# A change to a kernel

A Trainium2 kernel in raw Bass. Each change is traced through the code before it is run; then its result is given, and at the end why.

## The inputs

From the reference program:

~~~python
kernel_name = 'mk_adaln_attn_ffn_d1_seqx_r4_9fc849'
~~~

The reference program's inputs, by name, type and shape:

~~~text
x: float32 [8, 512, 256]
itok_B_0_7: int32 [8]
L0_cond_weight: float32 [8, 256, 256]
L0_cond_bias: float32 [8, 256]
L0_attn_W_Q: float32 [256, 256]
L0_attn_W_K: float32 [256, 256]
L0_attn_W_V: float32 [256, 256]
L0_attn_W_o: float32 [256, 256]
L0_cond2_wi: float32 [1024, 256]
L0_cond2_wo: float32 [256, 1024]
L0_cond2_common_wi_a: float32 [16, 256]
L0_cond2_common_wi_b: float32 [1024, 16]
L0_cond2_common_wo_a: float32 [16, 1024]
L0_cond2_common_wo_b: float32 [256, 16]
L0_cond2_experts_wi_a: float32 [8, 16, 256]
L0_cond2_experts_wi_b: float32 [8, 1024, 16]
L0_cond2_experts_wo_a: float32 [8, 16, 1024]
L0_cond2_experts_wo_b: float32 [8, 256, 16]
L0_ffn_w1: float32 [8, 256, 512]
L0_ffn_b1: float32 [8, 512]
L0_ffn_w2: float32 [8, 512, 512]
L0_ffn_b2: float32 [8, 512]
L0_ffn_w3: float32 [8, 512, 256]
L0_ffn_b3: float32 [8, 256]
L0_ffn_gate_w: float32 [256, 8]
L0_ffn_gate_b: float32 [8]
~~~

## The kernel

This version passes the check below. Parts that the changes do not touch are left out, as marked.

~~~python
from contextlib import ExitStack
import concourse.bass as bass
from concourse import mybir
F32 = mybir.dt.float32
F32R = mybir.dt.float32r
BF16 = mybir.dt.bfloat16
I32 = mybir.dt.int32
U32 = mybir.dt.uint32
ALU = mybir.AluOpType
ACT = mybir.ActivationFunctionType
AX = mybir.AxisListType
P = 128
B, S, D = 8, 512, 256
KD = D // P
TB = S // P
HEADS, DH = 16, 16
STRIP = 64
HC = HEADS * STRIP // P
PART = 32
F = 1024
KF = F // P
R = 16
# ... lines 23 to 29 stand in the diff
NT = B * TB
ROW = D + NE
# ... lines 32 to 40 left out
W_PIECE = 512
# ... lines 42 to 44 left out
PV_BANK = 6
PAIRS = HEADS // 2
QUADS = PAIRS // 2
# ... lines 48 to 52 left out
M_ROW = 32
MM_COLS = P + 2 * TB
M_LAG, ST_LAG, PV_LAG, NORM_LAG, SCALE_LAG = 4, 5, 12, 20, 21
STEPS = NORM_LAG + 2 + 6 * (QUADS - 2)
# ... lines 57 to 63 left out
            every(step - SCALE_LAG, 4 * CHUNKS, KD))
PT_SLOTS = 6
# ... lines 66 to 104 stand in the diff
    def take(name, kind):
        bank = rings[kind][turn[kind] % len(rings[kind])]
        turn[kind] += 1
        plan[name] = (bank, uses[bank])
        uses[bank] += 1
    for name in opening(attends, feeds):
        take(name, "linear")
    for step in range(STEPS):
        score, late, m, quad, norm, scale = work_at(step) if attends else (None,) * 6
# ... lines 114 to 119 left out
        if norm is not None:
            take(("nn", norm), "score")
        if scale is not None:
# ... lines 123 to 133 stand in the diff
    end_plan, end_uses = psum_plan(True, True, False)
    last_plan, last_uses = psum_plan(False, True, False)
    def __init__(self, b):
        first, end, last = (isinstance(b, int) and b == i for i in (0, B - 1, B))
        self.n = b
        self.b = None if last else b
        self.p = None if first else b - 1
        self.leads = not end and not last
        self.plan = (Round.first_plan if first else Round.end_plan if end else Round.last_plan if last
                     else Round.full_plan)
        self.opening = opening(not last, not first)
    def fillers(self, step):
        return fillers_at(step, self.b is not None, self.p is not None, self.leads)
    def start(self, i, more=0):
        if isinstance(self.n, int) and self.n == 0:
            return more
        if isinstance(self.n, int) and self.n == B:
            return Round.total(i) - Round.last_uses[i] + more
        return self.n * Round.full_uses[i] + (Round.first_uses[i] - Round.full_uses[i] + more)
    @staticmethod
    def total(i):
        return Round.first_uses[i] + (B - 2) * Round.full_uses[i] + Round.end_uses[i] + Round.last_uses[i]
def build_kernel(nc, xT, x_cond_w, x_cond_b, itok, wq, wk, wv, wo, wi_t, wo_t, lora_at, lora_wb, lora_ao, lora_bo,
# ... lines 157 to 162 left out
    part_a = ExitStack()
    with outer:
        def sb(name, shape, dt, ctx=outer):
            return ctx.enter_context(nc.sbuf_tensor(name, shape, dt))
        def sem(name):
            return outer.enter_context(nc.semaphore(name))
        bank = [outer.enter_context(nc.psum_tensor(f"bank{i}", [P, 512], F32)) for i in range(8)]
# ... lines 170 to 176 left out
        with attn:
# ... lines 178 to 183 left out
            cond_low = sb("cond_low", [P, KD, S], F32R, attn)
        with ExitStack() as weights:
# ... lines 186 to 192 stand in the diff
        wc_sb = sb("wc_sb", [P, KD, D], F32, part_a)
        bc_sb = sb("bc_sb", [P, KD], F32, part_a)
# ... lines 195 to 213 left out
        x_high = sb("x_high", [P, KD, S], F32R, part_a)
# ... lines 215 to 217 left out
        x_low = sb("x_low", [P, KD, S], F32R, part_a)
        wi_high = sb("wi_high", [P, KD, F], F32R, part_a)
        with ExitStack() as shared:
            wi_raw = sb("wi_raw", [P, KD, F], F32, shared)
        wi_low = sb("wi_low", [P, KD, F], F32R, part_a)
        wf_high = sb("wf_high", [P, KF, D], F32R, part_a)
# ... lines 224 to 232 stand in the diff
        with ExitStack() as shared:
            ao_raw = sb("ao_raw", [COPIES * RANK, F], F32, shared)
        ao = sb("ao", [COPIES * RANK, F], F32R, part_a)
# ... lines 236 to 252 stand in the diff
        glog = sb("glog", [P, TB, NE], F32, part_a)
        gmax = sb("gmax", [P, TB], F32, part_a)
# ... lines 255 to 329 left out
        full = [sem(f"bank{i}_filled") for i in range(8)]
        free = [sem(f"bank{i}_drained") for i in range(8)]
        s_itok = sem("s_itok")
        s_const = sem("s_const")
        s_sel_f = sem("s_sel_f")
        s_sel = sem("s_sel")
# ... lines 336 to 346 stand in the diff
        s_lora_i = sem("s_lora_i")
        s_lora_o = sem("s_lora_o")
        s_x1out = sem("s_x1out")
# ... lines 350 to 390 left out
        s_g2 = sem("s_g2")
        s_y = sem("s_y")
# ... lines 393 to 399 stand in the diff
            i, k = rd.plan[name]
            eng.wait_ge(full[i], rd.start(i, k + 1))
        def drained(eng, name, rd):
            i, k = rd.plan[name]
            eng.wait_ge(free[i], rd.start(i, k + 2))
        def vacant(eng, name, rd, after=()):
            least = {rd.plan[name][0]: rd.plan[name][1] + 1}
            for other in after:
                i, k = rd.plan[other]
                least[i] = max(least.get(i, 0), k + 2)
            for i, v in least.items():
                eng.wait_ge(free[i], rd.start(i, v))
        def at_bank(name, rd):
            return bank[rd.plan[name][0]]
        def done(ins, name, rd):
# ... lines 415 to 430 stand in the diff
                yield i, slice(at_col, at_col + (i + 1) * P)
                at_col += (i + 1) * P
# ... lines 433 to 443 left out
        LEAD_BANKS = (3, 7)
# ... lines 445 to 447 left out
        def _(sp):
# ... lines 449 to 451 left out
            def expert_of(b):
                return sp.value_load(itok_sb[0:1, bass.ds(b, 1)], min_val=0, max_val=NE - 1)
            def load_in(b, e):
                sp.dma_start(x_in[:, :, :], xT[bass.ds(b, 1), :, :, :].rearrange("o p k t -> (o p) k t")
                             ).then_inc(s_in, 16)
                sp.dma_start(wc_sb[:, :, :], x_cond_w[bass.ds(e, 1), :, :, :].rearrange("o p k t -> (o p) k t")
                             ).then_inc(s_in, 16)
# ... lines 459 to 465 stand in the diff
            def load_lora_o(e):
                sp.dma_start(ao_raw[:, :], lora_ao[bass.ds(e, 1), :, :].rearrange("o r n -> (o r) n")
                             ).then_inc(s_lora_o, 16)
# ... lines 469 to 484 stand in the diff
                    e_next = expert_of(b + 1)
                    if p is None:
                        filled(sp, conds[-1], rd)
# ... lines 488 to 500 stand in the diff
                    if b is not None:
                        load_res(b)
# ... lines 503 to 515 stand in the diff
                                 h_sb[:, :, :]).then_inc(s_hout, 16)
            e0 = expert_of(0)
# ... lines 518 to 521 left out
            sp.dma_start(mask_f[:, :], maskd).then_inc(s_const, 16)
            sp.dma_start(sel_f[:, :, :], sel).then_inc(s_sel_f, 16)
# ... lines 524 to 532 stand in the diff
            for b in range(1, B - 1):
                turn(Round(b))
            turn(Round(B - 1))
            turn(Round(B))
            sp.wait_ge(s_x1out, 16 * B + 1)
            sp.wait_ge(s_hout, 16 * B + 1)
            for i in range(8):
                sp.wait_ge(full[i], before_b[i])
                sp.wait_ge(free[i], before_b[i] + 1)
# ... lines 542 to 551 left out
            for r in range(NE):
# ... lines 553 to 555 left out
                if r >= W_SLOTS:
                    v_end = sp.value_load(run_end[0:1, r - W_SLOTS:r - W_SLOTS + 1], min_val=0, max_val=TILES)
                    v_out = sp.snap(v_end + before_c[BL3])
                    sp.wait_ge(full[BL3], v_out)
# ... lines 560 to 562 left out
                sp.dma_start(wst[:, (r + 1) % W_SLOTS, :, :].bitcast(F32),
                             wsplit[bass.ds(e_run, 1), :, :, :].rearrange("o p h n -> (o p) h n")).then_inc(s_w, 16)
# ... lines 565 to 567 left out
        def _(pe):
            for i in range(8):
                pe.sem_inc(free[i], 1)
            def mm(*a, **k):
                return nc.tensor.matmul(*a, **k)
            def product(rd, n, piece=None):
# ... lines 574 to 577 left out
                def dst():
                    return at_bank(n, rd)
# ... lines 580 to 589 left out
                elif what in ("q", "k"):
                    if n == ("q", 0) and p is not None:
                        for o in range(KD):
                            drained(pe, ("next", o), Round(b - 1))
# ... lines 594 to 612 left out
                elif what in ("qs", "ks"):
# ... lines 614 to 620 left out
                    for u in range(2):
                        for pair in range(4):
                            rows = slice(PART * pair, PART * (pair + 1))
                            ins = mm(at_bank(quad[pair], rd)[:, :], sel_sb[rows, slot + u, :], parts[rows, c, slot + u, :],
                                     start=(u == 0), stop=(u == 1))
# ... lines 626 to 644 stand in the diff
                    vacant(pe, n, rd)
                    for k in range(KD):
                        ins = mm(dst()[:, :], wo_sb[:, k, m * P:(m + 1) * P], ot_sb[:, k, :],
# ... lines 648 to 666 stand in the diff
                        if m == 0:
                            pe.wait_ge(s_merge_low, (p + 1) * MERGES)
                    per = KF // H_PIECES
                    for j in range(per * piece, per * (piece + 1)):
                        rows = slice(m * P, (m + 1) * P)
# ... lines 672 to 696 left out
            def turn(rd):
# ... lines 698 to 705 left out
                for step in range(STEPS):
# ... lines 707 to 710 left out
                    score, late, m, quad, norm, scale = work_at(step)
# ... lines 712 to 757 left out
                    if scale is not None:
                        n = ("nr", scale)
                        vacant(pe, n, rd)
                        pe.wait_ge(s_rrep, b * KD + scale + 1)
# ... lines 762 to 766 left out
                    if quad is not None:
# ... lines 768 to 770 left out
                        for kb in range(TB):
                            for c in range(4):
# ... lines 773 to 775 left out
                                ins = mm(at_bank(n, rd)[PART * c:PART * (c + 1), kb * P:S],
                                         values.rearrange("p a d -> p (a d)"),
                                         probs_t[:, h % PT_SLOTS, first:first + S - kb * P],
                                         start=(kb == 0), stop=(kb == TB - 1))
# ... lines 780 to 785 stand in the diff
            turn(Round(B))
            pe.wait_ge(s_ohot, 1)
            pe.wait_ge(s_rconst, 16 * N_RC)
            pe.wait_ge(free[PRE_BANK], before_b[PRE_BANK] + 1)
# ... lines 790 to 796 left out
            ins.then_inc(full[PRE_BANK], 1)
            pe.wait_ge(free[ID_BANK], before_b[ID_BANK] + 1)
# ... lines 799 to 813 left out
            def loads_until(j):
                return pe.value_load(nwait[0:1, bass.ds(j, 1)], min_val=16, max_val=16 * NE)
# ... lines 816 to 830 left out
            def dense(dst, high, low, where, first, width, ks):
                for k in range(ks):
                    cols = slice(first + k * width, first + (k + 1) * width)
# ... lines 834 to 881 left out
        def _(act):
            act.sem_inc(s_x1out, 1)
            def cast(b, n):
                act.wait_ge(s_wpiece, b * (16 * W_PIECES) + 16 * (n + 1))
                nc.scalar.copy(w_high[:, :], w_rest[:, :]).then_inc(s_whigh, 1)
            def take(rd, n, piece=None):
# ... lines 888 to 896 left out
                elif what in ("q", "k"):
                    filled(act, n, rd)
                    nc.scalar.copy(parts[:, m, 0 if what == "q" else 2, :], at_bank(n, rd)[:, :]).then_inc(s_hi, 1)
# ... lines 900 to 909 left out
                elif what == "ks" and m % 2 == 0:
                    filled(act, n, rd)
                    ins = nc.scalar.activation(k_sb[:, m, :], at_bank(n, rd)[:, :], ACT.Identity, bias=marks_sb[:, 0:1])
                elif what == "x1t":
# ... lines 914 to 919 stand in the diff
                    return
                elif what == "ht" and m == 1:
# ... lines 922 to 925 left out
                    nc.scalar.activation(gexp[:, :, :], gexp[:, :, :], ACT.Exp).then_inc(s_gexp, 1)
                    return
# ... lines 928 to 949 stand in the diff
                for n in rd.opening:
                    if p is None and n == ("q", 0):
                        act.wait_ge(s_const, 16 * N_CONST)
                        nc.scalar.copy(id_b[:, :], id_f[:, :])
                        nc.scalar.copy(mask_b[:, :], mask_f[:, :]).then_inc(s_idb, 1)
# ... lines 955 to 957 left out
                        nc.scalar.copy(wk_high[:, :, :], wk_raw[:, :, :]).then_inc(s_prep_high, 1)
                        nc.scalar.copy(wv_high[:, :, :], wv_raw[:, :, :]).then_inc(s_prep_high, 1)
                    if p is None and n == ("qs", 0):
# ... lines 961 to 964 left out
                        nc.scalar.copy(sel_sb[:, :, :], sel_f[:, :, :]).then_inc(s_sel, 1)
# ... lines 966 to 968 left out
                for step in range(STEPS):
# ... lines 970 to 975 left out
                    _, late, m, quad, _, _ = work_at(step)
                    if late is not None:
# ... lines 978 to 980 left out
                        for half in range(2):
                            n = ("st", g, u, half)
                            width = key_tiles_width[u]
# ... lines 984 to 986 left out
                    if m is not None:
                        n = ("m", m)
                        filled(act, n, rd)
                        for half in range(2):
                            rows = slice(STRIP * half + M_ROW, STRIP * half + M_ROW + 2)
# ... lines 992 to 1002 left out
                              n, rd)
                    if step in CAST_EARLY and p is not None:
# ... lines 1005 to 1020 stand in the diff
            turn(Round(B - 1))
            turn(Round(B))
# ... lines 1023 to 1027 left out
            def high(j, i, dst, n, s_high):
                act.wait_ge(full[i], fl(i, j))
                nc.scalar.copy(dst[:, :, :].rearrange("p k t -> p (k t)"), bank[i][:, 0:n]).then_inc(s_high, 1)
# ... lines 1031 to 1050 left out
        def _(dve):
            V = nc.vector
            dve.sem_inc(s_hout, 1)
            def low_part(rd, n):
                what, m = n
                p = rd.p
                if what == "x1t":
# ... lines 1058 to 1070 stand in the diff
                what, m = n
                b, p = rd.b, rd.p
# ... lines 1073 to 1082 left out
                elif what == "qs" and m % 2 == 1:
                    filled(dve, n, rd)
                    ins = V.tensor_copy(q_sb[:, m, :], at_bank(n, rd)[:, :])
# ... lines 1086 to 1097 stand in the diff
                    filled(dve, n, rd)
                    ins = V.tensor_tensor(x1t[:, m, :], at_bank(n, rd)[:, :], x1t[:, m, :], ALU.add)
                elif what == "hid" and piece in (None, KD - 1):
                    dve.wait_ge(s_hid_high, p * KF + (m + 1))
# ... lines 1102 to 1111 left out
                elif what == "gate":
# ... lines 1113 to 1115 left out
                    drained(dve, n, rd)
# ... lines 1117 to 1119 left out
                    V.tensor_tensor(gexp[:, :, :], glog[:, :, :], gmax[:, :].unsqueeze(2).to_broadcast([P, TB, NE]),
                                    ALU.subtract).then_inc(s_gneg, 1)
                    return
                elif what == "softmax":
                    dve.wait_ge(s_gexp, p + 1)
                    V.tensor_reduce(gsum[:, :], gexp[:, :, :], AX.X, ALU.add).then_inc(s_gchain, 1)
# ... lines 1126 to 1128 left out
                    V.tensor_tensor(h_sb[:, :, D:ROW], gexp[:, :, :], ginv[:, :].unsqueeze(2).to_broadcast([P, TB, NE]),
                                    ALU.mult).then_inc(s_hdone, 1)
# ... lines 1131 to 1134 left out
            def turn(rd):
                b, p = rd.b, rd.p
                for before, n in zip([None] + rd.opening, rd.opening + [None]):
                    if p is None and n == ("qs", 0):
                        dve.wait_ge(s_sel_f, 32)
                    if p is None and n == ("q", 0):
                        for w, (low, raw, high) in enumerate(((wq_low, wq_raw, wq_high), (wk_low, wk_raw, wk_high),
                                                              (wv_low, wv_raw, wv_high))):
# ... lines 1143 to 1153 stand in the diff
                        for n_fill, piece in rd.fillers(step - 1) if step > 0 else ():
                            take(rd, n_fill, piece)
                        continue
                    score, _, m, _, norm, scale = work_at(step)
                    quad = work_at(step - 1)[3]
                    if quad is not None and quad % 2 == 1:
                        n = ("pv", quad)
                        drained(dve, ("pv", quad - 1), rd)
# ... lines 1162 to 1166 left out
                    if score is not None:
# ... lines 1168 to 1175 left out
                        if u == CHUNKS - 1:
                            drained(dve, ("s", g, u, 1), rd)
# ... lines 1178 to 1183 left out
                    if norm is not None:
# ... lines 1185 to 1190 left out
                        drained(dve, n, rd)
# ... lines 1192 to 1194 left out
                    if scale is not None:
                        n = ("nr", scale)
                        filled(dve, n, rd)
# ... lines 1198 to 1216 stand in the diff
            turn(Round(B - 1))
            turn(Round(B))
# ... lines 1219 to 1225 left out
            for i in range(8):
                dve.wait_ge(full[i], before_b[i])
                dve.wait_ge(free[i], before_b[i] + 1)
            dve.wait_ge(s_rconst, 16 * N_RC)
# ... lines 1230 to 1234 left out
            for c in range(2):
                src = logits if c == 0 else lg2
# ... lines 1237 to 1246 left out
            V.tensor_tensor(hots[:, :, :], hot[0][:, :, :], hot[1][:, :, :], ALU.add).then_inc(s_ohot, 1)
            dve.wait_ge(full[PRE_BANK], before_b[PRE_BANK] + 1)
# ... lines 1249 to 1333 left out
            def low(j, i, dst, top, n, s_high):
# ... lines 1335 to 1379 left out
        def _(pool):
# ... lines 1381 to 1390 left out
            def load_piece(b, piece):
                cols = slice(piece * W_PIECE, (piece + 1) * W_PIECE)
# ... lines 1393 to 1395 left out
            def split_piece(b, piece):
                n = b * W_PIECES + piece
                cols = slice(piece * W_PIECE, (piece + 1) * W_PIECE)
# ... lines 1399 to 1485 left out
def kernel(**inputs):
# ... lines 1487 to 1490 left out
    def chunked(w):
        n, k, m = w.shape
        return w.reshape(n, k // P, P, m).transpose(0, 2, 1, 3)
    def get(name):
        return _np.asarray(inputs[name])
    def both(name):
        common, own = get("L0_cond2_common_" + name), get("L0_cond2_experts_" + name)
        return _np.stack([_np.concatenate([common, e], axis=common.shape.index(R)) for e in own])
    iota = _np.arange(P, dtype=_np.float32)
    data = {
# ... lines 1501 to 1505 left out
        "wk": chunked(get("L0_attn_W_K")[None])[0],
        "wv": chunked(get("L0_attn_W_V")[None])[0],
# ... lines 1508 to 1514 stand in the diff
        "gate_w": chunked(get("L0_ffn_gate_w")[None])[0],
        "gate_b": get("L0_ffn_gate_b").reshape(NE),
# ... lines 1517 to 1522 left out
        "tri": _np.triu(_np.ones((P, P), _np.float32), 1),
        "sel": _np.stack([_np.tile(_np.kron(_np.eye(2), _np.kron(rows, _np.eye(DH))), (4, 1))
# ... lines 1525 to 1531 stand in the diff
        "thr": _np.tile(_np.concatenate([_np.arange(2 * NT) * P, NE - _np.arange(NE), _np.tri(NE).reshape(-1),
                                         _np.arange(NE + 1)]).astype(_np.float32), (P, 1)),
# ... lines 1534 to 1546 left out
~~~

## The check

Each version is built for the chip and then run in the instruction-level simulator with its race detector on. The run must end, and the outputs must be finite and agree with the reference within bounds. A version can fail by a data race, a semaphore race, a deadlock, NaN or inf, wrong values, a read of memory that it has not written, or a refusal by the build. The simulator fills memory that was never written with NaN and refuses most reads of bytes that still belong to an earlier tile.

## Change 1, to the kernel above

~~~diff
--- before.py
+++ after.py
@@ -23,7 +23,8 @@
 RANK = 2 * R
 COPIES = 4
 LORA_PARTS = 4
-MERGES = 8
+BASE_PIECES = 4
+MERGES = KF // 2
 NE = 8
 H = 512
 KH = H // P
@@ -66,39 +67,37 @@
 BEHIND = 8
 HID_EARLY = 4
 H_PIECES = 4
-LOW_PIECES = 4
-HID_STEPS = [[(("hid", j), k) for k in range(KD)] for j in range(HID_EARLY, KF)]
-H_ITEMS = [(("h", t), piece) for t in range(TB) for piece in range(H_PIECES)]
-X1_STEP = [(("x1", t2), 0) for t2 in range(TB // 2)]
-def merge(n):
-    return (("merge", n), 0)
-MID = ([[item] for item in H_ITEMS[:7]] + [[]] + [[item] for item in H_ITEMS[7:12]] + [[]] +
-       [[item] for item in H_ITEMS[12:]] + [[], []])
-TAIL = [[(("next", 0), 0)], [(("next", 0), 1)], [(("next", 1), 0)], [(("next", 1), 1)], [(("ht", 0), 0)], [],
-        [(("ht", 1), 0)], [(("gate", 0), 0)], [(("softmax", 0), 0)]]
-FILL = HID_STEPS + [X1_STEP] + MID + TAIL
-MERGE_STEPS = {4: 0, 7: 1, 10: 2, 14: 3, 25: 4, 27: 5, 29: 6, 31: 7}
-LORA_O_STEPS, LORA_I_STEPS, LORA_FIRST_STEPS = {9: 0, 11: 1}, {19: 0, 21: 1}, {0: 0, 2: 1}
+HID = [[(("hid", j), k) for k in range(KD)] for j in range(HID_EARLY, KF)]
+ROWS = [(("h", t), piece) for t in range(TB) for piece in range(H_PIECES)]
+X1 = [(("x1", t2), 0) for t2 in range(TB // 2)]
+NEXT = [(("next", o), k) for o in range(KD) for k in range(KD)]
+FILL = {0: HID[0], 1: HID[1], 2: HID[2], 3: HID[3], 4: X1, 5: ROWS[0:1], 7: ROWS[1:2], 8: ROWS[2:3], 10: ROWS[3:4], 11: ROWS[4:5],
+        13: ROWS[5:6], 14: ROWS[6:7], 16: ROWS[7:8], 17: ROWS[8:9], 19: ROWS[9:10], 21: ROWS[10:11], 22: ROWS[11:12], 23: ROWS[12:13],
+        25: ROWS[13:15], 26: [ROWS[15], NEXT[0]], 27: NEXT[1:2], 28: NEXT[2:3], 29: [NEXT[3], (("ht", 0), 0)],
+        31: [(("ht", 1), 0)], 32: [(("gate", 0), 0)], 33: [(("softmax", 0), 0)]}
+TAIL_STEP = 26
+MERGE_STEPS = {27: 0, 28: 1, 29: 2, 30: 3}
+LORA_STEPS = {10: 0, 12: 1, 29: 2, 31: 3}
 IN_STEPS = PAIRS // 2
 CAST_STEPS = {9: 0, 15: 1, 21: 2, 27: 3, 32: 4}
 CASTS_AFTER = {("x1t", 1): 5, ("hid", 0): 6}
 CAST_EARLY = {1: 7}
 def fillers_at(step, attends, feeds, leads):
-    merges = [merge(MERGE_STEPS[step])] if attends and step in MERGE_STEPS else []
-    return [(name, piece) for name, piece in FILL[step] if (leads if name[0] == "next" else feeds)] + merges
+    merges = [(("merge", MERGE_STEPS[step]), 0)] if attends and step in MERGE_STEPS else []
+    return [(name, piece) for name, piece in FILL.get(step, []) if (leads if name[0] == "next" else feeds)] + merges
 def opening(attends, feeds):
     quads = [[(w, 4 * c + pair) for pair in range(4)] for c in range(KD) for w in ("qs", "ks")]
     order = [] if feeds else [("cond", o) for o in range(KD)]
     order += [("q", 0), ("k", 0), ("x1t", 0), ("x1t", 1), ("q", 1), ("k", 1), ("v", 0)]
-    order += quads[0] + quads[1] + [("hid", 0), ("v", 1)] + quads[2] + [("hid", 1)] + quads[3]
+    order += quads[0] + [("low_i", 0)] + quads[1] + [("hid", 0), ("v", 1)] + quads[2] + [("hid", 1)] + quads[3]
     order += [("hid", j) for j in range(2, HID_EARLY)]
     ours = ("cond", "q", "k", "v", "qs", "ks")
     return [n for n in order if (attends if n[0] in ours else feeds)]
 def psum_plan(attends, feeds, leads):
-    rings = {"linear": [4, 5, PV_BANK, 0, 1, 2, 3, 7], "score": [0, 1, 2], "filler": [3, 7], "st": [4, 5],
+    rings = {"linear": [4, 5, PV_BANK, 0, 1, 2, 3, 7], "score": [0, 1, 2], "filler": [3, 7], "tail": [3, 7, 0, 1, 2], "st": [4, 5],
              "pv": [PV_BANK]}
     if not attends:
-        rings["filler"] = rings["linear"]
+        rings["filler"] = rings["tail"] = rings["linear"]
     turn = dict.fromkeys(rings, 0)
     uses = [0] * 8
     plan = {}
@@ -123,11 +122,11 @@
             take(("nr", scale), "score")
         for name, piece in fillers_at(step, attends, feeds, leads):
             if piece == 0 and name[0] != "softmax":
-                take(name, "filler")
+                take(name, "tail" if step >= TAIL_STEP else "filler")
         if quad is not None:
             take(("pv", quad), "pv")
     return plan, uses
-assert len(FILL) == STEPS
+assert max(FILL) < STEPS
 class Round:
     first_plan, first_uses = psum_plan(True, False, True)
     full_plan, full_uses = psum_plan(True, True, True)
@@ -186,7 +185,7 @@
             wst = sb("wst", [P, W_SLOTS, 2, W_ALL], F32R, weights)
         attn_space = sb("attn_space", [P, 2, 2, W_ALL], F32)
         behind_attn = sb("behind_attn", [P, BEHIND, S], F32)
-        marks_sb = sb("marks_sb", [P, 5], F32, part_a)
+        marks_sb = sb("marks_sb", [P, 6], F32, part_a)
         mm_sb = sb("mm_sb", [P, MM_COLS], F32R, part_a)
         id_r = sb("id_r", [P, P], F32R, part_a)
         x1t = sb("x1t", [P, KD, S], F32, part_a)
@@ -224,9 +223,8 @@
         with ExitStack() as shared:
             wf_raw = sb("wf_raw", [P, KF, D], F32, shared)
         wf_low = sb("wf_low", [P, KF, D], F32R, part_a)
-        with ExitStack() as shared:
-            at_raw = sb("at_raw", [COPIES * RANK, D], F32, shared)
-        at = sb("at", [COPIES * RANK, D], F32R, part_a)
+        at_raw = sb("at_raw", [P, KD, RANK], F32, part_a)
+        at_cat = sb("at_cat", [P, KD, COPIES, RANK], F32R, part_a)
         with ExitStack() as shared:
             wb_raw = sb("wb_raw", [COPIES * RANK, F], F32, shared)
         wb = sb("wb", [COPIES * RANK, F], F32R, part_a)
@@ -236,17 +234,21 @@
         with ExitStack() as shared:
             bo_raw = sb("bo_raw", [COPIES * RANK, D], F32, shared)
         bo = sb("bo", [COPIES * RANK, D], F32R, part_a)
-        w_stage = sb("w_stage", [P, S], F32, part_a)
+        low_i = sb("low_i", [COPIES * RANK, S], F32R, part_a)
         with ExitStack() as shared:
             parts = sb("parts", [P, KD, 4, S], F32R, shared)
         hid_high = sb("hid_high", [P, KF, S], F32R, part_a)
         with ExitStack() as shared:
             sel_f = sb("sel_f", [P, 4, P], F32, shared)
+        with ExitStack() as shared:
+            wb_top = sb("wb_top", [COPIES * RANK, F], F32R, shared)
         hid_low = sb("hid_low", [P, KF, S], F32R, part_a)
         with ExitStack() as shared:
             mask_f = sb("mask_f", [P, P], F32, shared)
         with ExitStack() as shared:
             lora_top = sb("lora_top", [COPIES * RANK, F], F32R, shared)
+        with ExitStack() as shared:
+            w_stage = sb("w_stage", [P, 2, 2 * D], F32, shared)
         x1_sb = sb("x1_sb", [P, TB, D], F32, part_a)
         h_sb = sb("h_sb", [P, TB, ROW], F32, part_a)
         gw_sb = sb("gw_sb", [P, KD, NE], F32, part_a)
@@ -336,11 +338,14 @@
         s_mid = sem("s_mid")
         s_x_high = sem("s_x_high")
         s_x_low = sem("s_x_low")
-        s_stage = sem("s_stage")
+        s_base_high = sem("s_base_high")
+        s_base_low = sem("s_base_low")
+        s_stage = [sem(f"s_stage{i}") for i in range(2)]
         s_merge_high = sem("s_merge_high")
         s_merge_low = sem("s_merge_low")
         s_lora_high = sem("s_lora_high")
         s_lora_low = sem("s_lora_low")
+        s_low_high = sem("s_low_high")
         s_hid_high = sem("s_hid_high")
         s_in = sem("s_in")
         s_xres = sem("s_xres")
@@ -393,7 +398,7 @@
         s_sid = sem("s_sid")
         s_tick = sem("s_tick")
         s_add = sem("s_add")
-        N_CONST, N_MID, N_RC = 5, 3, 5
+        N_CONST, N_MID, N_RC = 5, 4, 5
         BX, BT1, BT2, BL1, BL2, BL3 = 0, 1, 2, 3, 4, 5
         block = outer.enter_context(nc.Block())
         def filled(eng, name, rd):
@@ -415,16 +420,14 @@
             ins.then_inc(full[rd.plan[name][0]], 1)
         def taken(ins, name, rd):
             ins.then_inc(free[rd.plan[name][0]], 1)
+        def base_piece(n):
+            cols = slice(n % 2 * 512, (n % 2 + 1) * 512)
+            return wi_high[:, n // 2, cols], wi_low[:, n // 2, cols], wi_raw[:, n // 2, cols]
         def merged(n):
-            if n < MERGES // 2:
-                k, cols = n % KD, slice(n // KD * S, (n // KD + 1) * S)
-                return wi_high[:, k, cols], wi_low[:, k, cols], wi_raw[:, k, cols], wi_t[:, k, cols]
-            rows = slice(2 * (n - MERGES // 2), 2 * (n - MERGES // 2) + 2)
-            return (*(w[:, rows, :].rearrange("p j d -> p (j d)") for w in (wf_high, wf_low, wf_raw)), wo_t[:, rows, :])
+            rows = slice(2 * n, 2 * n + 2)
+            return tuple(w[:, rows, :].rearrange("p j d -> p (j d)") for w in (wf_high, wf_low, wf_raw))
         def merges(rd, step):
             return [name for name, _ in rd.fillers(step) if name[0] == "merge"] if 0 <= step < STEPS else []
-        lora_i = ((wb_raw, wb, F, 4), (at_raw, at, D, 3))
-        lora_o = ((ao_raw, ao, F, 3), (bo_raw, bo, D, 4))
         def query_tiles(u):
             at_col = 0
             for i in SCORE_CHUNKS[u]:
@@ -459,7 +462,7 @@
                 sp.dma_start(bc_sb[:, :], x_cond_b[bass.ds(e, 1), :, :].rearrange("o p k -> (o p) k")
                              ).then_inc(s_in, 16)
             def load_lora_i(e):
-                sp.dma_start(at_raw[:, :], lora_at[bass.ds(e, 1), :, :].rearrange("o r n -> (o r) n")
+                sp.dma_start(at_raw[:, :, :], lora_at[bass.ds(e, 1), :, :, :].rearrange("o p k r -> (o p) k r")
                              ).then_inc(s_lora_i, 16)
                 sp.dma_start(wb_raw[:, :], lora_wb[bass.ds(e, 1), :, :].rearrange("o r n -> (o r) n")
                              ).then_inc(s_lora_i, 16)
@@ -469,16 +472,13 @@
                 sp.dma_start(bo_raw[:, :], lora_bo[bass.ds(e, 1), :, :].rearrange("o r n -> (o r) n")
                              ).then_inc(s_lora_o, 16)
             def stage(n):
-                sp.dma_start(w_stage[:, :], merged(n)[3].rearrange("p j d -> p (j d)") if n >= MERGES // 2
-                             else merged(n)[3]).then_inc(s_stage, 16)
+                sp.dma_start(w_stage[:, n % 2, :].rearrange("p (j d) -> p j d", j=2), wo_t[:, 2 * n:2 * n + 2, :]
+                             ).then_inc(s_stage[n % 2], 16)
             def load_res(b):
                 sp.dma_start(x1t[:, :, :], xT[bass.ds(b, 1), :, :, :].rearrange("o p k t -> (o p) k t")
                              ).then_inc(s_xres, 16)
             conds = [("cond", o) for o in range(KD)]
             x1s = [("x1", t2) for t2 in range(TB // 2)]
-            def stage_after(rd, n):
-                drained(sp, ("merge", n), rd)
-                stage((n + 1) % MERGES)
             def turn(rd):
                 b, p = rd.b, rd.p
                 if rd.leads:
@@ -488,13 +488,13 @@
                         for n in conds:
                             drained(sp, n, rd)
                     else:
-                        for i in LEAD_BANKS:
-                            sp.wait_ge(full[i], rd.start(i))
-                            sp.wait_ge(free[i], rd.start(i, 1))
+                        for o in range(KD):
+                            drained(sp, ("next", o), Round(p))
                     load_in(b + 1, e_next)
                 if b is not None and p is not None:
+                    e = expert_of(b)
                     filled(sp, ("merge", MERGES - 1), Round(p))
-                    load_lora_o(expert_of(b))
+                    load_lora_o(e)
                 if p is not None:
                     for n in x1s:
                         drained(sp, n, rd)
@@ -503,13 +503,16 @@
                     sp.dma_start(out[p:p + 1, :, :].rearrange("o (t p) d -> p (o t) d", p=P),
                                  x1_sb[:, :, :]).then_inc(s_x1out, 16)
                 if b is not None:
-                    for n in range(MERGES // 2 - 1):
-                        stage_after(rd, n)
-                    if rd.leads:
-                        filled(sp, ("merge", MERGES // 2 - 1), rd)
-                        load_lora_i(e_next)
-                    for n in range(MERGES // 2 - 1, MERGES if rd.leads else MERGES - 1):
-                        stage_after(rd, n)
+                    if p is not None:
+                        filled(sp, ("hid", KF - 1), rd)
+                        load_lora_i(e)
+                        sp.wait_ge(s_x1out, 16 * (p + 1) + 1)
+                    sp.wait_ge(s_lora_low, LORA_PARTS * b + 2)
+                    stage(0)
+                    stage(1)
+                    for n in range(2, MERGES):
+                        drained(sp, ("merge", n - 2), rd)
+                        stage(n)
                 if p is not None:
                     sp.wait_ge(s_hdone, p + 1)
                     sp.dma_start(hrows[p * S:(p + 1) * S, :].rearrange("(t p) d -> p t d", p=P),
@@ -524,9 +527,9 @@
             sp.dma_start(marks_sb[:, :], marks).then_inc(s_sel_f, 16)
             sp.dma_start(wo_sb[:, :, :], wo).then_inc(s_mid, 16)
             load_lora_i(e0)
-            stage(0)
+            load_lora_o(e0)
             load_res(0)
-            load_lora_o(e0)
+            sp.dma_start(wi_raw[:, :, :], wi_t).then_inc(s_mid, 16)
             sp.dma_start(gw_sb[:, :, :], gate_w).then_inc(s_mid, 16)
             sp.dma_start(gb_sb[:, :], gate_b.partition_broadcast(P)).then_inc(s_mid, 16)
             turn(Round(0))
@@ -626,19 +629,21 @@
                             if u == 1:
                                 done(ins, quad[pair], rd)
                     return
+                elif what == "low_i":
+                    vacant(pe, n, rd)
+                    pe.wait_ge(s_x_low, p * KD + KD)
+                    pe.wait_ge(s_lora_low, LORA_PARTS * p + 3)
+                    for k in range(KD):
+                        for x in (x_high, x_low):
+                            ins = mm(dst()[:, :], at_cat[:, k, :, :].rearrange("p c r -> p (c r)"), x[:, k, :],
+                                     start=(k == 0 and x is x_high), stop=(k == KD - 1 and x is x_low))
                 elif what == "merge":
                     vacant(pe, n, rd)
                     if m == 0:
                         pe.wait_ge(s_lora_low, LORA_PARTS * b + 2)
-                    if m == MERGES // 2:
-                        pe.wait_ge(s_lora_low, LORA_PARTS * b + 4)
-                    if m < MERGES // 2:
-                        k, cols = m % KD, slice(m // KD * S, (m // KD + 1) * S)
-                        ins = mm(dst()[:, :], at[:, k * P:(k + 1) * P], wb[:, cols], start=True, stop=True)
-                    else:
-                        for u in range(2):
-                            j = 2 * (m - MERGES // 2) + u
-                            ins = mm(dst()[:, u * D:(u + 1) * D], ao[:, j * P:(j + 1) * P], bo[:, :], start=True, stop=True)
+                    for u in range(2):
+                        ins = mm(dst()[:, u * D:(u + 1) * D], ao[:, (2 * m + u) * P:(2 * m + u + 1) * P], bo[:, :],
+                                 start=True, stop=True)
                 elif what == "x1t":
                     if m == 0:
                         drained(pe, ("nr", KD - 1), Round(p))
@@ -648,19 +653,17 @@
                                  start=(k == 0), stop=(k == KD - 1))
                 elif what == "hid":
                     if piece in (None, 0):
-                        vacant(pe, n, rd)
-                        if m == 0:
-                            pe.wait_ge(s_x_low, p * KD + KD)
-                            pe.wait_ge(s_merge_low, p * MERGES + 2)
-                        if m == KF // 2:
-                            pe.wait_ge(s_merge_low, p * MERGES + 4)
+                        vacant(pe, n, rd, [("low_i", 0)] if m == 0 else ())
+                    if m == 0:
+                        pe.wait_ge(s_lora_low, LORA_PARTS * p + 4)
                     for k in range(KD) if piece is None else (piece,):
                         cols = slice(m * P, (m + 1) * P)
                         for w, x in ((wi_high, x_high), (wi_high, x_low), (wi_low, x_high)):
-                            ins = mm(dst()[:, :], w[:, k, cols], x[:, k, :], start=(k == 0 and w is wi_high and x is x_high),
-                                     stop=(k == KD - 1 and w is wi_low))
+                            mm(dst()[:, :], w[:, k, cols], x[:, k, :], start=(k == 0 and w is wi_high and x is x_high),
+                               stop=False)
                     if piece not in (None, KD - 1):
                         return
+                    ins = mm(dst()[:, :], wb[:, m * P:(m + 1) * P], low_i[:, :], start=False, stop=True)
                 elif what == "h":
                     if piece == 0:
                         vacant(pe, n, rd, [("hid", j) for j in range(KF)] if m == 0 else ())
@@ -780,6 +783,7 @@
                         done(ins, n, rd)
             turn(Round(0))
             pe.wait_ge(s_mid, 16 * N_MID)
+            pe.wait_ge(s_base_low, BASE_PIECES)
             for b in range(1, B - 1):
                 turn(Round(b))
             turn(Round(B - 1))
@@ -914,6 +918,11 @@
                     drained(act, n, rd)
                     nc.scalar.copy(x_high[:, m, :], x1t[:, m, :]).then_inc(s_x_high, 1)
                     return
+                elif what == "low_i":
+                    filled(act, n, rd)
+                    nc.scalar.activation(low_i[:, :], at_bank(n, rd)[:, :], ACT.Identity, scale=2.0
+                                         ).then_inc(s_low_high, 1)
+                    return
                 elif what == "hid" and piece in (None, KD - 1):
                     filled(act, n, rd)
                     nc.scalar.activation(hid_high[:, m, :], at_bank(n, rd)[:, :], ACT.Relu).then_inc(s_hid_high, 1)
@@ -928,22 +937,31 @@
                 elif what == "x1":
                     if m == 0:
                         act.wait_ge(s_x1out, p * 16 + 1)
-                        act.wait_ge(s_lora_low, LORA_PARTS * p + 4 + (2 if b is not None else 0))
+                        drained(act, ("merge", MERGES - 1), Round(p))
                     filled(act, n, rd)
                     ins = nc.scalar.copy(x1_sb[:, 2 * m:2 * m + 2, :].rearrange("p t d -> p (t d)"), at_bank(n, rd)[:, :])
                 else:
                     return
                 taken(ins, n, rd)
-            def lora_high(parts_of, b, m):
-                raw, _, width, _ = parts_of[m]
-                n = LORA_PARTS * b + (2 if parts_of is lora_o else 0) + m
-                act.wait_ge(s_lora_o if parts_of is lora_o else s_lora_i, 32 * (b + 1))
-                if n:
-                    act.wait_ge(s_lora_low, n)
-                nc.scalar.copy(lora_top[:, 0:width], raw[:, :]).then_inc(s_lora_high, 1)
+            def lora_high(rd, n):
+                b, p = rd.b, rd.p
+                if n < 2:
+                    act.wait_ge(s_lora_o, 32 * (b + 1))
+                    if n == 0 and p is not None:
+                        act.wait_ge(s_x1out, 16 * (p + 1) + 1)
+                    if n == 1:
+                        act.wait_ge(s_lora_low, LORA_PARTS * b + 1)
+                else:
+                    act.wait_ge(s_lora_i, 32 * (b + 1))
+                    if n == 3 and p is not None:
+                        filled(act, ("h", TB - 1), rd)
+                dst, src = ((lora_top[:, :], ao_raw[:, :]), (lora_top[:, 0:D], bo_raw[:, :]),
+                            (at_cat[:, :, :, :], at_raw[:, :, :].unsqueeze(2).to_broadcast([P, KD, COPIES, RANK])),
+                            (wb_top[:, :], wb_raw[:, :]))[n]
+                nc.scalar.copy(dst, src).then_inc(s_lora_high, 1)
             def merge_high(rd, n):
                 drained(act, n, rd)
-                high, _, raw, _ = merged(n[1])
+                high, _, raw = merged(n[1])
                 nc.scalar.copy(high, raw).then_inc(s_merge_high, 1)
             def turn(rd):
                 b, p = rd.b, rd.p
@@ -1005,16 +1023,15 @@
                         cast(p, CAST_EARLY[step])
                     if step in CAST_STEPS:
                         cast(b, CAST_STEPS[step])
-                    if p is None and step in LORA_FIRST_STEPS:
-                        lora_high(lora_i, b, LORA_FIRST_STEPS[step])
-                    if step in LORA_O_STEPS:
-                        if p is not None and LORA_O_STEPS[step] == 0:
-                            act.wait_ge(s_x1out, (p + 1) * 16 + 1)
-                        lora_high(lora_o, b, LORA_O_STEPS[step])
-                    if rd.leads and step in LORA_I_STEPS:
-                        lora_high(lora_i, b + 1, LORA_I_STEPS[step])
+                    if step in LORA_STEPS:
+                        lora_high(rd, LORA_STEPS[step])
                     for n in merges(rd, step - 2):
                         merge_high(rd, n)
+                    if p is None and step < BASE_PIECES:
+                        if step == 0:
+                            act.wait_ge(s_mid, 16 * N_MID)
+                        high, _, raw = base_piece(step)
+                        nc.scalar.copy(high, raw).then_inc(s_base_high, 1)
             turn(Round(0))
             for b in range(1, B - 1):
                 turn(Round(b))
@@ -1058,13 +1075,19 @@
                     dve.wait_ge(s_x_high, p * KD + (m + 1))
                     V.tensor_tensor(x_low[:, m, :], x1t[:, m, :], x_high[:, m, :].bitcast(F32), ALU.subtract
                                     ).then_inc(s_x_low, 1)
-            def lora_low(parts_of, b, m):
-                raw, split, width, mark = parts_of[m]
-                dve.wait_ge(s_lora_high, LORA_PARTS * b + (2 if parts_of is lora_o else 0) + m + 1)
-                V.scalar_tensor_tensor(split[:, :], lora_top[:, 0:width].bitcast(F32), marks_sb[:, mark:mark + 1],
-                                       raw[:, :], ALU.mult, ALU.add).then_inc(s_lora_low, 1)
+            def lora_low(b, n):
+                dve.wait_ge(s_lora_high, LORA_PARTS * b + n + 1)
+                if n == 2:
+                    ins = V.tensor_tensor(at_cat[:, :, 2, :], at_raw[:, :, :], at_cat[:, :, 0, :].bitcast(F32), ALU.subtract)
+                else:
+                    split, high, raw, mark = {0: (ao[:, :], lora_top[:, :], ao_raw[:, :], 3),
+                                              1: (bo[:, :], lora_top[:, 0:D], bo_raw[:, :], 4),
+                                              3: (wb[:, :], wb_top[:, :], wb_raw[:, :], 5)}[n]
+                    ins = V.scalar_tensor_tensor(split, high.bitcast(F32), marks_sb[:, mark:mark + 1], raw,
+                                                 ALU.mult, ALU.add)
+                ins.then_inc(s_lora_low, 1)
             def merge_low(b, n):
-                high, low, raw, _ = merged(n[1])
+                high, low, raw = merged(n[1])
                 dve.wait_ge(s_merge_high, MERGES * b + n[1] + 1)
                 V.tensor_tensor(low, raw, high.bitcast(F32), ALU.subtract).then_inc(s_merge_low, 1)
             def take(rd, n, piece=None):
@@ -1086,12 +1109,18 @@
                 elif what == "ks" and m % 2 == 1:
                     filled(dve, n, rd)
                     ins = V.tensor_scalar(k_sb[:, m, :], at_bank(n, rd)[:, :], marks_sb[:, 0:1], None, ALU.add)
+                elif what == "low_i":
+                    dve.wait_ge(s_low_high, p + 1)
+                    rows = slice(RANK, 2 * RANK)
+                    ins = V.scalar_tensor_tensor(low_i[rows, :], at_bank(n, rd)[rows, :], 2.0, low_i[rows, :].bitcast(F32),
+                                                 ALU.mult, ALU.subtract)
                 elif what == "merge":
-                    dve.wait_ge(s_stage, 16 * (MERGES * b + m + 1))
-                    if p is not None:
-                        filled(dve, ("hid", 3) if m < 2 else ("hid", KF - 1) if m < MERGES // 2 else ("h", TB - 1), rd)
+                    dve.wait_ge(s_stage[m % 2], 16 * (MERGES // 2 * b + m // 2 + 1))
+                    if m == 0 and p is not None:
+                        filled(dve, ("h", TB - 1), rd)
                     filled(dve, n, rd)
-                    ins = V.scalar_tensor_tensor(merged(m)[2], at_bank(n, rd)[:, :], 2.0, w_stage[:, :], ALU.mult, ALU.add)
+                    ins = V.scalar_tensor_tensor(merged(m)[2], at_bank(n, rd)[:, :], 2.0, w_stage[:, m % 2, :],
+                                                 ALU.mult, ALU.add)
                 elif what == "x1t":
                     if m == 0:
                         dve.wait_ge(s_xres, p * 16 + 16)
@@ -1143,11 +1172,11 @@
                             dve.wait_ge(s_prep_high, w + 1)
                             V.scalar_tensor_tensor(low[:, :, :], raw[:, :, :], DH ** -0.5 if w == 0 else 1.0,
                                                    high[:, :, :].bitcast(F32), ALU.mult, ALU.subtract).then_inc(s_prep, 1)
-                    if n == ("hid", 0):
+                    if n == ("low_i", 0):
                         low_part(rd, before)
                     if n is not None:
                         take(rd, n)
-                    if before is not None and n != ("hid", 0):
+                    if before is not None and n != ("low_i", 0):
                         low_part(rd, before)
                 for step in range(STEPS):
                     if b is None:
@@ -1198,19 +1227,17 @@
                         taken(V.tensor_tensor(ot_sb[:, scale, :], ot_sb[:, scale, :], at_bank(n, rd)[:, :], ALU.mult), n, rd)
                     for n_fill, piece in rd.fillers(step - 1) if step > 0 else ():
                         take(rd, n_fill, piece)
-                    if p is None and step - 1 in LORA_FIRST_STEPS:
-                        lora_low(lora_i, b, LORA_FIRST_STEPS[step - 1])
-                    if step - 1 in LORA_O_STEPS:
-                        lora_low(lora_o, b, LORA_O_STEPS[step - 1])
-                    if rd.leads and step - 1 in LORA_I_STEPS:
-                        lora_low(lora_i, b + 1, LORA_I_STEPS[step - 1])
+                    if step - 1 in LORA_STEPS:
+                        lora_low(b, LORA_STEPS[step - 1])
                     for n in merges(rd, step - 3):
                         merge_low(b, n)
-                for n_fill, piece in rd.fillers(STEPS - 1):
-                    take(rd, n_fill, piece)
-                for step in range(STEPS - 3, STEPS):
-                    for n in merges(rd, step):
-                        merge_low(b, n)
+                    if p is None and 0 < step <= BASE_PIECES:
+                        high, low, raw = base_piece(step - 1)
+                        dve.wait_ge(s_base_high, step)
+                        V.tensor_tensor(low, raw, high.bitcast(F32), ALU.subtract).then_inc(s_base_low, 1)
+                if p is not None:
+                    for n_fill, piece in rd.fillers(STEPS - 1):
+                        take(rd, n_fill, piece)
             turn(Round(0))
             for b in range(1, B - 1):
                 turn(Round(b))
@@ -1508,7 +1535,7 @@
         "wo": chunked(get("L0_attn_W_o").reshape(KD, 2, 4, DH, D).transpose(0, 2, 1, 3, 4).reshape(1, D, D))[0],
         "wi_t": chunked(get("L0_cond2_wi").T[None])[0],
         "wo_t": chunked(get("L0_cond2_wo").T[None])[0],
-        "lora_at": _np.tile(both("wi_a"), (1, COPIES, 1)),
+        "lora_at": chunked(both("wi_a").transpose(0, 2, 1)),
         "lora_wb": _np.tile(both("wi_b").transpose(0, 2, 1), (1, COPIES, 1)),
         "lora_ao": _np.tile(both("wo_a"), (1, COPIES, 1)),
         "lora_bo": _np.tile(both("wo_b").transpose(0, 2, 1), (1, COPIES, 1)),
@@ -1525,7 +1552,8 @@
                           for rows in ([[1, 0, 0, 1]], [[0, 1, 0, 0]], [[1, 1, 0, 0]], [[0, 0, 0, 1]])],
                          axis=1).astype(_np.float32),
         "marks": _np.stack([(iota % STRIP // 2 == M_ROW // 2), (iota % PART < DH), (iota % PART >= DH),
-                            -1.0 * (iota >= 2 * RANK), -1.0 * (iota % (2 * RANK) >= RANK)], axis=1).astype(_np.float32),
+                            -1.0 * (iota >= 2 * RANK), -1.0 * (iota % (2 * RANK) >= RANK), -1.0 * (iota >= 3 * RANK)],
+                           axis=1).astype(_np.float32),
         "iota_r": _np.tile(iota, (P, 1)),
         "iota_t": _np.tile(_np.arange(TW, dtype=_np.float32), (P, 1)),
         "tok": (_np.arange(NT)[None, :] * P + _np.arange(P)[:, None] + 1).astype(_np.float32),
~~~

### Trace

1. Diff in order.
 - Constants: MERGES becomes KF//2 = 4, BASE_PIECES = 4.
 - FILL becomes a dict. LORA_STEPS is {10:0, 12:1, 29:2, 31:3}. MERGE_STEPS is 27 to 30.
 - opening gains ("low_i",0). psum_plan gains the ring "tail" [3,7,0,1,2], used from step 26.
 - marks_sb goes to 6 columns. `at` is replaced by at_raw and at_cat; low_i is new. wb_top is laid over hid_low, w_stage over x1_sb.
 - New semaphores: s_base_high, s_base_low, s_low_high and two s_stage. N_MID = 4.
 - merged() covers wf only; base_piece covers wi.
 - SP: waits, loads and stages move. PE: product low_i, shorter merge, hid with an added wb·low_i product, wait on s_base_low.
 - ACT and DVE: low_i, lora and base splits. Host: lora_at layout, marks column 5.

2. Arithmetic. at_cat copies 0, 1 and 3 hold rounded A; copy 2 holds `at_raw - at_cat[...,0,:]`. Both x_high and x_low are accumulated, so PSUM rows 32c..32c+31 hold A·x, with the low part of A for c = 2. ACT writes low_i = 2·psum rounded. DVE makes rows 32..63 the remainder, 2·psum − high. wb uses mark 5, −1 for rows ≥ 96, so rows 96..127 are raw − high and the rest are rounded raw. The four terms are high·high, low·high, Alow·high and high·low. The factor 2 appears once. Host: [NE,32,256] becomes [NE,256,32], then chunked to [NE,128,2,32], matching the DMA into [P,KD,RANK].

3. Could hid be left unclosed or unstarted? start is true only at k=0 with wi_high and x_high; every base product has stop=False; the piece KD−1 path reaches `ins = mm(dst()..., wb..., low_i, start=False, stop=True)`. Piece 0 returns early. One start and one stop per group.

4. low_i order. PE waits s_x_low ≥ 2p+2 and s_lora_low ≥ 4p+3. ACT waits filled and increments s_low_high; DVE waits p+1, overwrites rows 32..63, then falls to taken. hid 0 has `vacant(..., [("low_i", 0)])`, which needs count k+2, so both writers are done. The next ACT write waits on a later matmul's full; the Trainium skill's TensorE page states that MATMULs complete in program order. The DVE operands all start at partition 32, one of them in PSUM.

5. Does DVE deadlock in Round(8)? Its opening is x1t0, x1t1, low_i, hid0 and so on. Taking low_i needs x_low 1, the low part of `before`. `if n == ("low_i", 0): low_part(before)` comes before the take. Closed there.

6. Raw and split pairs share bytes (wb_raw/wb, ao_raw/ao, bo_raw/bo, wi_raw/wi_low, wf_raw/wf_low). load_lora_i(e) follows filled ("hid",7), so PE has finished wb; since hid 0 waited 4p+4, the splits have finished at_raw and wb_raw too. load_lora_o follows filled ("merge",3) of Round(p). The counts 32(b+1) match one load pair in the prologue plus one in each of rounds 1 to b. Round 7 also loads for itself, as Round 8's hid requires.

7. lora_top, w_stage and x1_sb are each 4096 bytes at one address. Round b: x1 waits drained merge 3 of p, then writes; lora 0 waits s_x1out ≥ 16(p+1)+1; lora 1 waits s_lora_low ≥ 4b+1; stage(0) waits 4b+2 and x1out. Next round's x1 again waits for merge 3. The old s_lora_low wait before x1 is no longer needed, because merge 0 of p itself waited for 4p+2, which covers both uses of lora_top. In round 0, mask_f is read by ACT before ACT writes lora_top.

8. wb_top lies on hid_low[:, 0:2]. ACT writes it at step 31 after filled ("h",3), whose last piece is ROWS[15] at step 26. DVE reads it at step 32, then itself writes the next hid_low. In round 0, sel_f's printed reader is ACT's own earlier copy.

9. Stage counts. Stages 0 and 2 give s_stage[0] 32 per round, and DVE waits 16(2b + m//2 + 1): b=0 gives 16 then 32; b=7 gives 240 then 256. Stage(2) is issued after merge 0 is drained, so no slot or semaphore is shared in flight. The source wo_t[:, 2n:2n+2, :] has shape [128,2,256], equal to the destination view.

10. Merge steps with STEPS = 20+2+12 = 34: PE 27..30, DVE take 28..31, ACT high 29..32, DVE low 30..33, all inside the loop, so dropping the trailing merge loop loses nothing. DVE overwrites wf_raw after filled ("h",3). The h wait (p+1)·4 matches four increments. Softmax at 33 is taken by the remaining tail for p not None; round 0 has nothing at 33.

11. Base split. s_mid collects wo, wi_raw, gw, gb = 64. ACT steps 0..3 increment s_base_high and DVE steps 1..4 wait for it at 1..4; PE waits for s_base_low 4 before Round(1), the first hid. The removed s_merge_low waits in hid guarded wi, which no longer changes.

12. Tail banks: next0 3, merge0 7, next1 0, merge1 1, ht0 2, merge2 3, merge3 7, ht1 0, gate 1. h3 sits in 7, while next0 is in 3, so the overlap at step 26 is clean. merge0 waits for h3 drained, merge2 for next0 (complete at 27), ht1 for next1 (complete at 29). Could the score ring cross? By the lags, score steps end at 23 and m at 25; nn1 is at 32 and nr1 at 33. With 48+8+2 earlier takes, nn1 gets bank 58 mod 3 = 1, the same as gate at 32. The plan takes norm, scale, then fillers. PE shows scale before five omitted lines and then quad; the filler issue position is not printed, though that gap has room for the same order. Gate then waits for nn1, which DVE drains at step 32, ahead of its gate take at 33.

13. SP. Round 1 waits drained next 0 and 1 of Round(0), which leads, before reloading x_in; this names the readers directly. filled merge 3 of Round(0) needs stage(3), issued after merge 1 drained in the previous turn. No cycle. Rounds 1 to 6 repeat this; Round 7 has no leads and skips the reload.

14. at_cat rewrite at step 29: ACT has already waited filled low_i of this round, so PE has read it; PE's own wait had covered DVE's read. The broadcast copy has three free dims.

15. Space: at (1024 B) goes to 256+1024, w_stage (2048) goes to low_i (2048), marks grow by 4. Growth is about 260 bytes plus padding. Four more semaphores.

16. Weighing: no fault found. The riskiest access is the gate/nn1 bank 1 sharing, closed by the plan's counts if PE keeps plan order; the riskiest printed one is x1_sb over w_stage, closed by `drained(act, ("merge", MERGES - 1), Round(p))`. The forecast is a pass.

Verdict before the run: it passes the check (chance of passing: 82 in 100).

### Result

The version passed the check. It also gave the right result on a Trainium2 chip.

## Why change 1 passed

A near version failed with a semaphore race:

~~~text
SemaphoreRace: DVE (I-10945) waits for semaphore $125 s_stage >= 16, which can be met by SP (I-126) (incremented it to 16) and also by SP (I-127) (incremented it to 32): on hardware the wait may pass after either.
~~~

From that version to this one:

~~~diff
--- before.py
+++ after.py
@@ -341,5 +341,5 @@
         s_base_high = sem("s_base_high")
         s_base_low = sem("s_base_low")
-        s_stage = sem("s_stage")
+        s_stage = [sem(f"s_stage{i}") for i in range(2)]
         s_merge_high = sem("s_merge_high")
         s_merge_low = sem("s_merge_low")
@@ -474,5 +474,5 @@
             def stage(n):
                 sp.dma_start(w_stage[:, n % 2, :].rearrange("p (j d) -> p j d", j=2), wo_t[:, 2 * n:2 * n + 2, :]
-                             ).then_inc(s_stage, 16)
+                             ).then_inc(s_stage[n % 2], 16)
             def load_res(b):
                 sp.dma_start(x1t[:, :, :], xT[bass.ds(b, 1), :, :, :].rearrange("o p k t -> (o p) k t")
@@ -1116,5 +1116,5 @@
                                                  ALU.mult, ALU.subtract)
                 elif what == "merge":
-                    dve.wait_ge(s_stage, 16 * (MERGES * b + m + 1))
+                    dve.wait_ge(s_stage[m % 2], 16 * (MERGES // 2 * b + m // 2 + 1))
                     if m == 0 and p is not None:
                         filled(dve, ("h", TB - 1), rd)
~~~

`SP` issues `stage(0)` and `stage(1)` with nothing between them, so two DMAs that fill different halves of `w_stage` are in flight together. In the near version both increment one `s_stage`. `DVE` waits for 16 in round 0 before it reads half 0, and the message says that both `SP (I-126)` and `SP (I-127)` can meet that wait. The message gives no source line, but only `stage` increments `s_stage`, and the first two calls, which bring it to 16 and to 32, are `stage(0)` and `stage(1)`.

The Trainium skill's DMA page gives the reason: up to 16 engines post their increments independently, so a later DMA's early increments can fill an earlier one's count. `merge` 0 could then read a half that has not fully landed. The near version on a chip: not run.

The passing version keeps this right by `.then_inc(s_stage[n % 2], 16)` and `dve.wait_ge(s_stage[m % 2], 16 * (MERGES // 2 * b + m // 2 + 1))`. Stages 0 and 2 share semaphore 0, and 1 and 3 share semaphore 1. `drained(sp, ("merge", n - 2), rd)` lets `stage(2)` start only after `DVE` has consumed stage 0. Round 0 waits for 16 then 32 on each, and round 7 for 240 then 256, always with one DMA in flight per semaphore. The next round's `stage(0)` follows `s_x1out`, whose source `x1` waited for the last `merge` to be drained.

The trace in hindsight. The forecast was right. Step 9 decided it: one semaphore per slot, with its counts recounted correctly.

Step 13 is false in "filled merge 3 of Round(0) needs stage(3)". `filled` waits for the matmul. Round 0 has no `ht`, so there the tail ring gives `merge` 3 bank 3, last used by `next` 0, and its bank wait needs no stage at all. The absence of a cycle stands.

Step 12 lists its tail banks without a limit, but they hold only for rounds 1 to 6: round 0 puts `merge` 2 and 3 in banks 2 and 3, and round 7, which has no `next`, puts `merge` 0 to 3 in banks 3, 7, 1 and 2. Step 12 also rested partly on left-out lines: the score takes, the steps of `nn` 1 and `nr` 1, and where `PE` issues fillers. The result settles that doubt for this version. Step 16 ranked that bank and the `x1_sb` overlay above the two stage DMAs in flight, which is where the near version broke.

To carry over. When a change issues two DMAs back to back into two slots, check that each slot has its own semaphore or that every wait counts both DMAs, and that the next DMA on a semaphore is issued only after the previous one's waiter has passed or after the increments that the waiter counts have all arrived.
